# A change to a kernel

A Trainium2 kernel in raw Bass. Each change is traced through the code before it is run; then its result is given, and at the end why.

## The inputs

From the reference program:

~~~python
kernel_name = 'mk_sandwich_d1_jaxref_r8_12d6d6'
~~~

The reference program's inputs, by name, type and shape:

~~~text
L0_attn_x: float32 [32, 256, 128]
L0_attn_A_param: float32 [128]
L0_attn_B_vec: float32 [128]
L0_attn_C_vec: float32 [128]
L0_attn_D_vec: float32 [128]
L0_attn_W_proj: float32 [128, 128]
L0_attn_b_proj: float32 [128]
L0_attn_gamma: float32 [128]
L0_attn_beta: float32 [128]
L0_ffn_W_r: float32 [128, 128]
L0_ffn_W_k: float32 [128, 128]
L0_ffn_W_v: float32 [128, 128]
L0_ffn_mu_r: float32 [128]
L0_ffn_mu_k: float32 [128]
~~~

## The kernel

This version passes the check below.

~~~python
import concourse.bass as bass
from concourse import mybir
from contextlib import ExitStack
P = 128
SEQ = 256
HALF = 4
TILES = 2 * HALF
HW = HALF * P
GW = TILES * P
EPS = 1e-5
def sandwich(nc, x, A_param, B_vec, C_vec, D_vec, W_proj, b_proj, gamma, beta, W_r, W_k, W_v, mu_r, mu_k, out):
    fp32 = mybir.dt.float32
    ALU = mybir.AluOpType
    ACT = mybir.ActivationFunctionType
    AX = mybir.AxisListType.X
    tokens = x.shape[0] * x.shape[1]
    GROUPS = tokens // GW
    LAST = GROUPS - 1
    x_dram = x.rearrange("b l c -> (b l) c").rearrange("(n p) c -> p n c", p=P)
    out_dram = out.rearrange("b l c -> (b l) c").rearrange("(n p) c -> p n c", p=P)
    def column(v):
        return v.rearrange("(p a) -> p a", a=1)
    ctx = ExitStack()
    with ctx:
        def sb(name, *shape):
            return ctx.enter_context(nc.sbuf_tensor(name, [P, *shape], fp32))
        def pb(name):
            return ctx.enter_context(nc.psum_tensor(name, [P, HW], fp32))
        def sem(name):
            return ctx.enter_context(nc.semaphore(name))
        ident = sb("ident", P)
        prefix_ones = sb("prefix_ones", SEQ)
        neg_half = sb("neg_half", TILES)
        eps_tile = sb("eps_tile", TILES)
        a_col = sb("a_col", 1)
        b_col = sb("b_col", 1)
        c_col = sb("c_col", 1)
        d_col = sb("d_col", 1)
        bias_col = sb("bias_col", 1)
        bias_row = sb("bias_row", P)
        gamma_row = sb("gamma_row", P)
        beta_row = sb("beta_row", P)
        mu_rows = sb("mu_rows", 2, P)
        w_rk = sb("w_rk", 2, P)
        w_pv = sb("w_pv", 2, P)
        a_pow = sb("a_pow", 1, 8)
        pow_up = sb("pow_up", SEQ)
        pow_down = sb("pow_down", SEQ)
        pow_token = sb("pow_token", 2, P)
        mixed = sb("mixed", 4, P)
        mixed_T = sb("mixed_T", 4, P)
        pv_T = sb("pv_T", 2, P)
        sums = sb("sums", 8)
        x_all = sb("x_all", GROUPS * GW)
        xn = [sb(f"xn{h}", HW) for h in range(2)]
        xn_pow = [sb(f"xn_pow{h}", HW) for h in range(2)]
        xnT = [sb(f"xnT{h}", HW) for h in range(2)]
        conv_scaled = [sb(f"conv_scaled{h}", HW) for h in range(2)]
        conv = [sb(f"conv{h}", HW) for h in range(2)]
        gelu = [sb(f"gelu{h}", HW) for h in range(2)]
        y = [sb(f"y{h}", HW) for h in range(2)]
        ts_ = [sb(f"t_scaled{h}", HW) for h in range(2)]
        tsT = [sb(f"tsT{h}", 2, SEQ + 1) for h in range(2)]
        k_act = [sb(f"k_act{h}", HW) for h in range(2)]
        tanh = [sb(f"tanh{h}", HW) for h in range(2)]
        f = [sb(f"f{h}", HW) for h in range(2)]
        junk = sb("junk", GW)
        def stats(name):
            return {"raw": sb(f"{name}_raw", TILES, 6),
                    **{k: sb(f"{name}_{k}", TILES) for k in ("diff", "m2", "sq", "msum", "negmean", "ve", "r")}}
        Sx, Sy, St, Sf = (stats(n) for n in ("sx", "sy", "st", "sf"))
        z_var = sb("z_var", TILES)
        z_ve = sb("z_ve", TILES)
        z_r = sb("z_r", TILES)
        x_bias = sb("x_bias", TILES)
        y_shift = sb("y_shift", TILES)
        t_shift = sb("t_shift", TILES)
        f_shift = sb("f_shift", TILES)
        out_bias = sb("out_bias", TILES)
        ps_xT, ps_prefix, ps_z0, ps_z1, ps_tT, ps_k, ps_r, ps_v = (
            pb(n) for n in ("ps_xT", "ps_prefix", "ps_z0", "ps_z1", "ps_tT", "ps_k", "ps_r", "ps_v"))
        ps_z = [ps_z0, ps_z1]
        s_vecs, s_rows, s_wts = sem("vecs_loaded"), sem("rows_loaded"), sem("weights_loaded")
        s_const, s_A, s_pow, s_chain = sem("constants"), sem("A_ready"), sem("powers_ready"), sem("setup_chain")
        s_mixed, s_setupT, s_ready = sem("mixed_ready"), sem("setup_transposed"), sem("weights_ready")
        s_bias, s_filled = sem("bias_ready"), sem("filled")
        s_x0, s_x1, s_xrest = sem("x0_loaded"), sem("x1_loaded"), sem("x_rest_loaded")
        x_stats, x_moments, x_scale = sem("x_stats"), sem("x_moments"), sem("x_scale")
        xn_ready, xn_pow_ready, xT_ready, xT_copied = (sem(n) for n in (
            "xn_ready", "xn_pow_ready", "xT_ready", "xT_copied"))
        prefix_ready, scaled_ready, conv_ready, gelu_ready = (sem(n) for n in (
            "prefix_ready", "scaled_ready", "conv_ready", "gelu_ready"))
        z_ready, y_scaled, y_ready = sem("z_ready"), sem("y_scaled"), sem("y_ready")
        z_squares, z_scale = sem("z_squares"), sem("z_scale")
        y_stats, y_moments, y_scale, t_ready = (sem(n) for n in ("y_stats", "y_moments", "y_scale", "t_ready"))
        t_stats, t_moments, t_scale = sem("t_stats"), sem("t_moments"), sem("t_scale")
        ts_ready, tT_ready, tT_copied = sem("ts_ready"), sem("tT_ready"), sem("tT_copied")
        k_ready, r_ready, relu_done, k_act_ready, tanh_done, v_ready, f_ready = (sem(n) for n in (
            "k_ready", "r_ready", "relu_done", "k_act_ready", "tanh_done", "v_ready", "f_ready"))
        f_stats, f_moments, f_scale = sem("f_stats"), sem("f_moments"), sem("f_scale")
        out_partial, out_ready, stored = sem("out_partial"), sem("out_ready"), sem("stored")
        pc = {n: sem(f"pool_{n}") for n in ("x", "z", "y", "t", "f", "f_shift")}
        dc = {n: (sem(f"dve_{n}_diff"), sem(f"dve_{n}_sq")) for n in ("x", "y", "t", "f")}
        block = ctx.enter_context(nc.Block())
        def tile(t, j):
            return t[:, j * P:(j + 1) * P]
        def xa(g, j, n=1):
            return x_all[:, bass.ds(g * GW + j * P, n * P)]
        def later(eng, s, value, g):
            if not isinstance(g, int) or value > 0:
                eng.wait_ge(s, value)
        @block.sync
        def _(sp):
            sp.dma_start(x_all[:, 0:GW].rearrange("p (n c) -> p n c", c=P), x_dram[:, 0:TILES, :]).then_inc(s_x0, 16)
            sp.dma_start(x_all[:, GW:2 * GW].rearrange("p (n c) -> p n c", c=P),
                         x_dram[:, TILES:2 * TILES, :]).then_inc(s_x1, 16)
            with sp.Fori(2, GROUPS) as g:
                sp.dma_start(x_all[:, bass.ds(g * GW, GW)].rearrange("p (n c) -> p n c", c=P),
                             x_dram[:, bass.ds(g * TILES, TILES), :]).then_inc(s_xrest, 16)
            with sp.Fori(0, GROUPS) as g:
                sp.wait_ge(out_ready, g + 1)
                sp.dma_start(out_dram[:, bass.ds(g * TILES, TILES), :],
                             x_all[:, bass.ds(g * GW, GW)].rearrange("p (n c) -> p n c", c=P)).then_inc(stored, 16)
            sp.wait_ge(stored, 16 * GROUPS)
        @block.gpsimd
        def _(pool):
            g_ = nc.gpsimd
            g_.memset(ident[:], 0.0).then_inc(s_filled, 1)
            g_.memset(prefix_ones[:], 1.0).then_inc(s_filled, 1)
            g_.memset(neg_half[:], -0.5)
            g_.memset(eps_tile[:], EPS)
            for h in range(2):
                g_.memset(tsT[h][:, :, 0:1], 0.0)
            pool.wait_ge(s_filled, 2)
            g_.affine_select(out=ident[:], in_=ident[:], compare_op=ALU.not_equal, fill=1.0, base=0,
                             pattern=[[-1, P]], channel_multiplier=1)
            g_.affine_select(out=prefix_ones[:], in_=prefix_ones[:], compare_op=ALU.is_ge, fill=0.0, base=0,
                             pattern=[[1, SEQ]], channel_multiplier=-1).then_inc(s_const, 1)
            def inverse_std(s, done, g):
                g_.tensor_tensor(s["r"][:], s["ve"][:], neg_half[:], ALU.pow).then_inc(done, 1)
                g_.tensor_scalar(s["negmean"][:], s["msum"][:], -0.5, None, ALU.mult).then_inc(done, 1)
                pool.wait_ge(done, 2 * g + 2)
            def pre_scale(g):
                pool.wait_ge(x_moments, g + 1)
                later(pool, xn_ready, 2 * g, g)
                inverse_std(Sx, pc["x"], g)
                g_.tensor_tensor(x_bias[:], Sx["negmean"][:], Sx["r"][:], ALU.mult).then_inc(x_scale, 1)
            def xn_times_pow(g, h):
                n = 2 * g + h
                pool.wait_ge(xn_ready, n + 1)
                later(pool, prefix_ready, n - 1, g)
                g_.tensor_tensor(xn_pow[h][:].rearrange("p (q l) -> p q l", l=SEQ),
                                 xn[h][:].rearrange("p (q l) -> p q l", l=SEQ),
                                 pow_token[:].rearrange("p j c -> p (j c)")[:, None, :].to_broadcast([P, 2, SEQ]),
                                 ALU.mult).then_inc(xn_pow_ready, 1)
            def z_scale_of(g):
                pool.wait_ge(z_squares, g + 1)
                later(pool, y_scaled, 2 * g, g)
                g_.tensor_tensor(z_ve[:], z_var[:], eps_tile[:], ALU.add).then_inc(pc["z"], 1)
                pool.wait_ge(pc["z"], g + 1)
                g_.tensor_tensor(z_r[:], z_ve[:], neg_half[:], ALU.pow).then_inc(z_scale, 1)
            def add_beta(g, h):
                pool.wait_ge(y_scaled, 2 * g + h + 1)
                yv = y[h][:].rearrange("p (j c) -> p j c", c=P)
                g_.tensor_tensor(yv, yv, beta_row[:, None, :].to_broadcast([P, HALF, P]), ALU.add).then_inc(y_ready, 1)
            def y_scale_of(g):
                pool.wait_ge(y_moments, g + 1)
                later(pool, t_ready, g, g)
                inverse_std(Sy, pc["y"], g)
                g_.tensor_tensor(y_shift[:], Sy["negmean"][:], Sy["r"][:], ALU.mult).then_inc(y_scale, 1)
            def t_scale_of(g):
                pool.wait_ge(t_moments, g + 1)
                later(pool, f_scale, g, g)
                later(pool, ts_ready, 2 * g, g)
                g_.tensor_tensor(St["r"][:], St["ve"][:], neg_half[:], ALU.pow).then_inc(t_scale, 1)
                g_.tensor_copy(t_shift[:], y_shift[:]).then_inc(pc["t"], 1)
            def f_scale_of(g):
                pool.wait_ge(f_moments, g + 1)
                inverse_std(Sf, pc["f"], g)
                g_.tensor_tensor(f_shift[:], Sf["negmean"][:], Sf["r"][:], ALU.mult).then_inc(pc["f_shift"], 1)
                later(pool, out_ready, g, g)
                pool.wait_ge(pc["t"], g + 1)
                pool.wait_ge(pc["f_shift"], g + 1)
                g_.tensor_tensor(out_bias[:], f_shift[:], t_shift[:], ALU.add).then_inc(f_scale, 1)
            def body(g, pre=True, mid=True, back=True, tail=True):
                if tail:
                    f_scale_of(g - 2)
                if back:
                    t_scale_of(g - 1)
                if mid:
                    z_scale_of(g)
                if pre:
                    pre_scale(g + 1)
                if mid:
                    add_beta(g, 0)
                    add_beta(g, 1)
                if pre:
                    xn_times_pow(g + 1, 0)
                if mid:
                    y_scale_of(g)
                if pre:
                    xn_times_pow(g + 1, 1)
            pool.wait_ge(s_const, 1)
            pre_scale(0)
            pool.wait_ge(s_pow, 1)
            xn_times_pow(0, 0)
            xn_times_pow(0, 1)
            pool.wait_ge(s_rows, 16 * 5)
            body(0, back=False, tail=False)
            body(1, tail=False)
            body(2)
            with pool.Fori(3, LAST) as g:
                body(g)
            body(LAST, pre=False)
            body(GROUPS, pre=False, mid=False)
            body(GROUPS + 1, pre=False, mid=False, back=False)
        @block.scalar
        def _(act):
            a_ = nc.scalar
            for dst, src in ((a_col, A_param), (b_col, B_vec), (c_col, C_vec), (d_col, D_vec), (bias_col, b_proj)):
                act.dma_start(dst[:], column(src)).then_inc(s_vecs, 16)
            for i, w in enumerate((W_proj, W_v)):
                act.dma_start(w_pv[:, i, :], w).then_inc(s_wts, 16)
            for i, w in enumerate((W_r, W_k)):
                act.dma_start(w_rk[:, i, :], w).then_inc(s_wts, 16)
            for dst, src in ((mu_rows[:, 0, :], mu_r), (mu_rows[:, 1, :], mu_k), (bias_row[:], b_proj),
                             (gamma_row[:], gamma), (beta_row[:], beta)):
                act.dma_start(dst, src.partition_broadcast(P)).then_inc(s_rows, 16)
            act.wait_ge(s_vecs, 16 * 5)
            a_.activation(a_pow[:, 0, 0:1], a_col[:], ACT.Sigmoid).then_inc(s_A, 1)
            def normalise(g, h):
                n = 2 * g + h
                act.wait_ge(x_scale, g + 1)
                later(act, xT_ready, n - 1, g)
                later(act, xn_pow_ready, n - 1, g)
                for j in range(HALF):
                    k = h * HALF + j
                    last = a_.activation(tile(xn[h], j), xa(g, k), ACT.Identity, bias=x_bias[:, k:k + 1],
                                         scale=Sx["r"][:, k:k + 1])
                last.then_inc(xn_ready, 1)
            def copy_xT(g, h):
                n = 2 * g + h
                act.wait_ge(xT_ready, n + 1)
                later(act, z_ready, n - 1, g)
                a_.activation(xnT[h][:], ps_xT[:], ACT.Identity, bias=bias_col[:]).then_inc(xT_copied, 1)
            def gelu_of(g, h):
                n = 2 * g + h
                act.wait_ge(conv_ready, n + 1)
                later(act, z_ready, n - 1, g)
                a_.activation(gelu[h][:], conv[h][:], ACT.Gelu).then_inc(gelu_ready, 1)
            def square_z(g):
                later(act, z_scale, g, g)
                for h in range(2):
                    act.wait_ge(z_ready, 2 * g + h + 1)
                    for j in range(HALF):
                        k = h * HALF + j
                        last = a_.activation(tile(junk, k), tile(ps_z[h], j), ACT.Square, scale=float(P) ** -0.5,
                                             accum_out=z_var[:, k:k + 1])
                last.then_inc(z_squares, 1)
            def finish(g):
                act.wait_ge(out_partial, g + 1)
                for k in range(TILES):
                    last = a_.activation(xa(g, k), xa(g, k), ACT.Identity, bias=out_bias[:, k:k + 1])
                last.then_inc(out_ready, 1)
            def copy_tT(g, h):
                n = 2 * g + h
                act.wait_ge(tT_ready, n + 1)
                later(act, r_ready, n - 1, g)
                a_.activation(tsT[h][:, :, 1:SEQ + 1], ps_tT[:].rearrange("p (q l) -> p q l", l=SEQ),
                              ACT.Copy).then_inc(tT_copied, 1)
            def relu_k(g, h):
                n = 2 * g + h
                act.wait_ge(k_ready, n + 1)
                later(act, v_ready, n - 1, g)
                a_.activation(k_act[h][:], ps_k[:], ACT.Relu).then_inc(relu_done, 1)
            def square_k(g, h):
                act.wait_ge(relu_done, 2 * g + h + 1)
                a_.activation(k_act[h][:], k_act[h][:], ACT.Square).then_inc(k_act_ready, 1)
            def tanh_r(g, h):
                n = 2 * g + h
                act.wait_ge(r_ready, n + 1)
                later(act, f_ready, n - 1, g)
                a_.activation(tanh[h][:], ps_r[:], ACT.Tanh, scale=0.5).then_inc(tanh_done, 1)
            def body(g, pre=True, mid=True, back=True, tail=True):
                if mid:
                    copy_xT(g, 0)
                    gelu_of(g, 0)
                    copy_xT(g, 1)
                    gelu_of(g, 1)
                    square_z(g)
                if back:
                    copy_tT(g - 1, 0)
                    copy_tT(g - 1, 1)
                if pre:
                    normalise(g + 1, 0)
                if back:
                    relu_k(g - 1, 0)
                    tanh_r(g - 1, 0)
                    square_k(g - 1, 0)
                if pre:
                    normalise(g + 1, 1)
                if back:
                    relu_k(g - 1, 1)
                    tanh_r(g - 1, 1)
                    square_k(g - 1, 1)
                if tail:
                    finish(g - 2)
            normalise(0, 0)
            normalise(0, 1)
            act.wait_ge(s_bias, 1)
            body(0, back=False, tail=False)
            body(1, tail=False)
            body(2)
            with act.Fori(3, LAST) as g:
                body(g)
            body(LAST, pre=False)
            body(GROUPS, pre=False, mid=False)
            body(GROUPS + 1, pre=False, mid=False, back=False)
        @block.vector
        def _(dve):
            v_ = nc.vector
            link_count = [0]
            def link(ins):
                link_count[0] += 1
                ins.then_inc(s_chain, 1)
                dve.wait_ge(s_chain, link_count[0])
            def moments(s, name, g, source, stats_done, moments_done, used, ready=None):
                for k in range(TILES):
                    if ready is not None and k % HALF == 0:
                        dve.wait_ge(ready, 2 * g + k // HALF + 1)
                    last = v_.bn_stats(s["raw"][:, k, :], source(k))
                last.then_inc(stats_done, 1)
                join(s, name, g, stats_done, moments_done, used)
            def join(s, name, g, stats_done, moments_done, used, eps=EPS):
                even_mean, even_m2, odd_mean, odd_m2 = (s["raw"][:, :, c] for c in (1, 2, 4, 5))
                dve.wait_ge(stats_done, g + 1)
                later(dve, used, g, g)
                v_.tensor_tensor(s["diff"][:], even_mean, odd_mean, ALU.subtract).then_inc(dc[name][0], 1)
                v_.tensor_tensor(s["msum"][:], even_mean, odd_mean, ALU.add)
                v_.scalar_tensor_tensor(s["m2"][:], even_m2, P * eps, odd_m2, ALU.add, ALU.add)
                dve.wait_ge(dc[name][0], g + 1)
                v_.scalar_tensor_tensor(s["sq"][:], s["diff"][:], 0.25, s["diff"][:], ALU.mult,
                                        ALU.mult).then_inc(dc[name][1], 1)
                dve.wait_ge(dc[name][1], g + 1)
                v_.scalar_tensor_tensor(s["ve"][:], s["m2"][:], 1.0 / P, s["sq"][:], ALU.mult,
                                        ALU.add).then_inc(moments_done, 1)
            def pre_moments(g):
                if isinstance(g, int) and g < 2:
                    dve.wait_ge((s_x0, s_x1)[g], 16)
                else:
                    dve.wait_ge(s_xrest, 16 * (GROUPS - 2))
                moments(Sx, "x", g, lambda k: xa(g, k), x_stats, x_moments, x_scale)
            def convolve(g, h):
                n = 2 * g + h
                dve.wait_ge(prefix_ready, n + 1)
                v_.tensor_tensor(conv_scaled[h][:].rearrange("p (q l) -> p q l", l=SEQ),
                                 ps_prefix[:].rearrange("p (q l) -> p q l", l=SEQ),
                                 pow_down[:, None, :].to_broadcast([P, 2, SEQ]), ALU.mult).then_inc(scaled_ready, 1)
                dve.wait_ge(scaled_ready, n + 1)
                dve.wait_ge(xT_copied, n + 1)
                later(dve, gelu_ready, n - 1, g)
                v_.scalar_tensor_tensor(conv[h][:], ps_xT[:], d_col[:], conv_scaled[h][:], ALU.mult,
                                        ALU.add).then_inc(conv_ready, 1)
            def scale_z(g, h):
                dve.wait_ge(z_scale, g + 1)
                for j in range(HALF):
                    k = h * HALF + j
                    last = v_.scalar_tensor_tensor(tile(y[h], j), tile(ps_z[h], j), z_r[:, k:k + 1], gamma_row[:],
                                                   ALU.mult, ALU.mult)
                last.then_inc(y_scaled, 1)
            def residual(g):
                dve.wait_ge(y_scale, g + 1)
                for k in range(TILES):
                    last = v_.scalar_tensor_tensor(xa(g, k), tile(y[k // HALF], k % HALF), Sy["r"][:, k:k + 1],
                                                   xa(g, k), ALU.mult, ALU.add)
                last.then_inc(t_ready, 1)
            def scale_t(g, h):
                n = 2 * g + h
                dve.wait_ge(t_scale, g + 1)
                later(dve, tT_ready, n - 1, g)
                v_.tensor_tensor(ts_[h][:].rearrange("p (j c) -> p j c", c=P),
                                 xa(g, h * HALF, HALF).rearrange("p (j c) -> p j c", c=P),
                                 St["r"][:, h * HALF:(h + 1) * HALF, None].to_broadcast([P, HALF, P]),
                                 ALU.mult).then_inc(ts_ready, 1)
            def gate(g, h):
                n = 2 * g + h
                later(dve, out_partial, g, g)
                dve.wait_ge(v_ready, n + 1)
                dve.wait_ge(tanh_done, n + 1)
                v_.scalar_tensor_tensor(f[h][:], tanh[h][:], 1.0, ps_v[:], ALU.add, ALU.mult).then_inc(f_ready, 1)
            def gate_stats(g, h):
                dve.wait_ge(f_ready, 2 * g + h + 1)
                for j in range(HALF):
                    last = v_.bn_stats(Sf["raw"][:, h * HALF + j, :], tile(f[h], j))
                if h == 1:
                    last.then_inc(f_stats, 1)
                    join(Sf, "f", g, f_stats, f_moments, f_scale, 4 * EPS)
            def add_f(g):
                dve.wait_ge(f_scale, g + 1)
                for k in range(TILES):
                    last = v_.scalar_tensor_tensor(xa(g, k), tile(f[k // HALF], k % HALF), Sf["r"][:, k:k + 1],
                                                   xa(g, k), ALU.mult, ALU.add)
                last.then_inc(out_partial, 1)
            def body(g, pre=True, mid=True, back=True, tail=True):
                if mid:
                    convolve(g, 0)
                if tail:
                    gate(g - 2, 1)
                    gate_stats(g - 2, 1)
                if mid:
                    convolve(g, 1)
                if back:
                    dve.wait_ge(t_ready, g)
                    moments(St, "t", g - 1, lambda k: xa(g - 1, k), t_stats, t_moments, t_scale)
                if pre:
                    pre_moments(g + 1)
                if back:
                    scale_t(g - 1, 0)
                    scale_t(g - 1, 1)
                if tail:
                    add_f(g - 2)
                if mid:
                    scale_z(g, 0)
                    scale_z(g, 1)
                    moments(Sy, "y", g, lambda k: tile(y[k // HALF], k % HALF), y_stats, y_moments, y_scale, y_ready)
                if back:
                    gate(g - 1, 0)
                    gate_stats(g - 1, 0)
                if mid:
                    residual(g)
            pre_moments(0)
            dve.wait_ge(s_vecs, 16 * 5)
            v_.memset(pow_up[:, 0:1], 1.0)
            link(v_.tensor_tensor(pow_down[:, SEQ - 1:SEQ], c_col[:], b_col[:], ALU.mult))
            dve.wait_ge(s_A, 1)
            for k in range(8):
                n = 1 << k
                power = a_pow[:, 0, k:k + 1]
                v_.tensor_scalar(pow_up[:, n:2 * n], pow_up[:, 0:n], power, None, ALU.mult)
                step = v_.tensor_scalar(pow_down[:, SEQ - 2 * n:SEQ - n], pow_down[:, SEQ - n:SEQ], power, None,
                                        ALU.mult)
                if k < 7:
                    step = v_.tensor_tensor(a_pow[:, 0, k + 1:k + 2], power, power, ALU.mult)
                link(step)
            v_.tensor_copy(sums[:, 7:8], pow_up[:, 0:1]).then_inc(s_mixed, 1)
            dve.wait_ge(s_rows, 16 * 5)
            link(v_.reduce_sum(sums[:, 4:5], bias_row[:], axis=AX))
            link(v_.tensor_scalar(sums[:, 5:6], sums[:, 4:5], 1.0 / P, None, ALU.mult))
            v_.tensor_scalar(bias_col[:], bias_col[:], sums[:, 5:6], None, ALU.subtract).then_inc(s_bias, 1)
            dve.wait_ge(s_wts, 16 * 4)
            mixed_pairs = mixed[:].rearrange("p (w m) c -> p w m c", m=2)
            link(v_.tensor_tensor(mixed_pairs[:, :, 0, :], w_rk[:], mu_rows[:], ALU.mult))
            link(v_.tensor_tensor(mixed_pairs[:, :, 1, :], w_rk[:], mixed_pairs[:, :, 0, :], ALU.subtract))
            link(v_.reduce_sum(sums[:, 0:4], mixed[:], axis=AX))
            link(v_.tensor_scalar(sums[:, 0:4], sums[:, 0:4], 1.0 / P, None, ALU.mult))
            v_.tensor_tensor(mixed[:], mixed[:], sums[:, 0:4, None].to_broadcast([P, 4, P]),
                             ALU.subtract).then_inc(s_mixed, 1)
            dve.wait_ge(s_setupT, 1)
            v_.tensor_copy(pow_token[:].rearrange("p j c -> p (j c)"), ps_v[:, 0:SEQ]).then_inc(s_pow, 1)
            dve.wait_ge(s_setupT, 2)
            link(v_.reduce_sum(sums[:, 4:5], ps_k[:, 0:P], axis=AX))
            link(v_.tensor_scalar(sums[:, 5:6], sums[:, 4:5], 1.0 / P, None, ALU.mult))
            v_.tensor_scalar(pv_T[:, 0, :], ps_k[:, 0:P], sums[:, 5:6], None, ALU.subtract)
            v_.tensor_copy(pv_T[:, 1, :], ps_k[:, P:2 * P])
            dve.wait_ge(s_setupT, 3)
            v_.tensor_copy(mixed_T[:].rearrange("p w c -> p (w c)"), ps_r[:]).then_inc(s_ready, 1)
            body(0, back=False, tail=False)
            body(1, tail=False)
            body(2)
            with dve.Fori(3, LAST) as g:
                body(g)
            body(LAST, pre=False)
            body(GROUPS, pre=False, mid=False)
            body(GROUPS + 1, pre=False, mid=False, back=False)
        @block.tensor
        def _(pe):
            t_ = nc.tensor
            pe.wait_ge(s_const, 1)
            pe.wait_ge(s_mixed, 1)
            for j in range(2):
                last = t_.transpose(ps_v[:, j * P:(j + 1) * P], pow_up[:, j * P:(j + 1) * P], ident[:])
            last.then_inc(s_setupT, 1)
            pe.wait_ge(s_wts, 16 * 4)
            for j in range(2):
                last = t_.transpose(ps_k[:, j * P:(j + 1) * P], w_pv[:, j, :], ident[:])
            last.then_inc(s_setupT, 1)
            pe.wait_ge(s_mixed, 2)
            for j in range(4):
                last = t_.transpose(ps_r[:, j * P:(j + 1) * P], mixed[:, j, :], ident[:])
            last.then_inc(s_setupT, 1)
            def transpose_xn(g, h):
                n = 2 * g + h
                pe.wait_ge(xn_ready, n + 1)
                later(pe, conv_ready, n, g)
                for j in range(HALF):
                    last = t_.transpose(tile(ps_xT, j), tile(xn[h], j), ident[:])
                last.then_inc(xT_ready, 1)
            def prefix_sum(g, h):
                n = 2 * g + h
                pe.wait_ge(xn_pow_ready, n + 1)
                later(pe, scaled_ready, n, g)
                for q in range(2):
                    t_.matmul(ps_prefix[:, q * SEQ:(q + 1) * SEQ], tile(xn_pow[h], 2 * q), prefix_ones[:],
                              start=True, stop=False)
                    last = t_.matmul(ps_prefix[:, q * SEQ + P:(q + 1) * SEQ], tile(xn_pow[h], 2 * q + 1),
                                     prefix_ones[:, 0:P], start=False, stop=True)
                last.then_inc(prefix_ready, 1)
            def project(g, h):
                n = 2 * g + h
                pe.wait_ge(gelu_ready, n + 1)
                pe.wait_ge(xT_copied, n + 1)
                later(pe, y_scaled, n - 1, g)
                for j in range(HALF):
                    t_.matmul(tile(ps_z[h], j), tile(gelu[h], j), pv_T[:, 0, :], start=True, stop=False)
                    last = t_.matmul(tile(ps_z[h], j), tile(xnT[h], j), ident[:], is_transpose=True,
                                     start=False, stop=True)
                last.then_inc(z_ready, 1)
            def transpose_t(g, h):
                n = 2 * g + h
                pe.wait_ge(ts_ready, n + 1)
                later(pe, tT_copied, n, g)
                for j in range(HALF):
                    last = t_.transpose(tile(ps_tT, j), tile(ts_[h], j), ident[:])
                last.then_inc(tT_ready, 1)
            def keys(g, h):
                n = 2 * g + h
                pe.wait_ge(tT_copied, n + 1)
                later(pe, relu_done, n, g)
                k_out = ps_k[:].rearrange("p (q l) -> p q l", l=SEQ)
                t_.matmul(k_out, mixed_T[:, 2, :], tsT[h][:, :, 1:SEQ + 1], start=True, stop=False)
                t_.matmul(k_out, mixed_T[:, 3, :], tsT[h][:, :, 0:SEQ], start=False, stop=True).then_inc(k_ready, 1)
            def gates(g, h):
                n = 2 * g + h
                later(pe, tanh_done, n, g)
                for j in range(HALF):
                    q, l = j // 2, (j % 2) * P
                    t_.matmul(tile(ps_r, j), tsT[h][:, q, l + 1:l + 1 + P], mixed_T[:, 0, :], start=True, stop=False)
                    last = t_.matmul(tile(ps_r, j), tsT[h][:, q, l:l + P], mixed_T[:, 1, :], start=False, stop=True)
                last.then_inc(r_ready, 1)
            def values(g, h):
                n = 2 * g + h
                pe.wait_ge(k_act_ready, n + 1)
                later(pe, f_ready, n, g)
                for j in range(HALF):
                    last = t_.matmul(tile(ps_v, j), tile(k_act[h], j), pv_T[:, 1, :], start=True, stop=True)
                last.then_inc(v_ready, 1)
            def body(g, pre=True, mid=True, back=True):
                if mid:
                    transpose_xn(g, 1)
                    prefix_sum(g, 1)
                    project(g, 0)
                    project(g, 1)
                if back:
                    transpose_t(g - 1, 0)
                    keys(g - 1, 0)
                    transpose_t(g - 1, 1)
                    gates(g - 1, 0)
                    keys(g - 1, 1)
                    values(g - 1, 0)
                    gates(g - 1, 1)
                    values(g - 1, 1)
                if pre:
                    transpose_xn(g + 1, 0)
                    prefix_sum(g + 1, 0)
            pe.wait_ge(s_ready, 1)
            transpose_xn(0, 0)
            prefix_sum(0, 0)
            body(0, back=False)
            body(1)
            body(2)
            with pe.Fori(3, LAST) as g:
                body(g)
            body(LAST, pre=False)
            body(GROUPS, pre=False, mid=False)
_INS = ["x", "A_param", "B_vec", "C_vec", "D_vec", "W_proj", "b_proj", "gamma", "beta",
        "W_r", "W_k", "W_v", "mu_r", "mu_k"]
def kernel(**inputs):
    import numpy as _np
    import concourse.bacc as _bacc
    from concourse import mybir as _mybir
    from concourse.bass_utils import run_bass_kernel_spmd as _run
    nc = _bacc.Bacc("TRN2", target_bir_lowering=False, num_devices=1)
    arrays, args = {}, []
    for i, name in enumerate(_INS):
        a = _np.ascontiguousarray(inputs[("L0_attn_" if i < 9 else "L0_ffn_") + name])
        arrays[f"in_{name}"] = a
        args.append(nc.dram_tensor(f"in_{name}", a.shape, _mybir.dt.from_np(a.dtype), kind="ExternalInput").ap())
    shape = inputs["L0_attn_x"].shape
    args.append(nc.dram_tensor("out_x", shape, _mybir.dt.float32, kind="ExternalOutput").ap())
    sandwich(nc, *args)
    return _run(nc, [arrays], core_ids=[0]).results[0]["out_x"]
~~~

## The check

Each version is built for the chip and then run in the instruction-level simulator with its race detector on. The run must end, and the outputs must be finite and agree with the reference within bounds. A version can fail by a data race, a semaphore race, a deadlock, NaN or inf, wrong values, a read of memory that it has not written, or a refusal by the build. The simulator fills memory that was never written with NaN and refuses most reads of bytes that still belong to an earlier tile.

## Change 1, to the kernel above

~~~diff
--- before.py
+++ after.py
@@ -73,8 +73,8 @@
         z_ve = sb("z_ve", TILES)
         z_r = sb("z_r", TILES)
         x_bias = sb("x_bias", TILES)
-        y_shift = sb("y_shift", TILES)
         t_shift = sb("t_shift", TILES)
+        t_shift_older = sb("t_shift_older", TILES)
         f_shift = sb("f_shift", TILES)
         out_bias = sb("out_bias", TILES)
         ps_xT, ps_prefix, ps_z0, ps_z1, ps_tT, ps_k, ps_r, ps_v = (
@@ -98,8 +98,9 @@
         k_ready, r_ready, relu_done, k_act_ready, tanh_done, v_ready, f_ready = (sem(n) for n in (
             "k_ready", "r_ready", "relu_done", "k_act_ready", "tanh_done", "v_ready", "f_ready"))
         f_stats, f_moments, f_scale = sem("f_stats"), sem("f_moments"), sem("f_scale")
-        out_partial, out_ready, stored = sem("out_partial"), sem("out_ready"), sem("stored")
-        pc = {n: sem(f"pool_{n}") for n in ("x", "z", "y", "t", "f", "f_shift")}
+        f_scaled, out_ready = sem("f_scaled"), sem("out_ready")
+        stored = sem("stored")
+        pc = {n: sem(f"pool_{n}") for n in ("x", "z", "y", "t", "older", "f", "f_shift")}
         dc = {n: (sem(f"dve_{n}_diff"), sem(f"dve_{n}_sq")) for n in ("x", "y", "t", "f")}
         block = ctx.enter_context(nc.Block())
         def tile(t, j):
@@ -118,7 +119,7 @@
                 sp.dma_start(x_all[:, bass.ds(g * GW, GW)].rearrange("p (n c) -> p n c", c=P),
                              x_dram[:, bass.ds(g * TILES, TILES), :]).then_inc(s_xrest, 16)
             with sp.Fori(0, GROUPS) as g:
-                sp.wait_ge(out_ready, g + 1)
+                sp.wait_ge(out_ready, 2 * g + 2)
                 sp.dma_start(out_dram[:, bass.ds(g * TILES, TILES), :],
                              x_all[:, bass.ds(g * GW, GW)].rearrange("p (n c) -> p n c", c=P)).then_inc(stored, 16)
             sp.wait_ge(stored, 16 * GROUPS)
@@ -129,6 +130,7 @@
             g_.memset(prefix_ones[:], 1.0).then_inc(s_filled, 1)
             g_.memset(neg_half[:], -0.5)
             g_.memset(eps_tile[:], EPS)
+            g_.memset(t_shift[:], 0.0)
             for h in range(2):
                 g_.memset(tsT[h][:, :, 0:1], 0.0)
             pool.wait_ge(s_filled, 2)
@@ -166,25 +168,37 @@
             def y_scale_of(g):
                 pool.wait_ge(y_moments, g + 1)
                 later(pool, t_ready, g, g)
-                inverse_std(Sy, pc["y"], g)
-                g_.tensor_tensor(y_shift[:], Sy["negmean"][:], Sy["r"][:], ALU.mult).then_inc(y_scale, 1)
+                g_.tensor_tensor(Sy["r"][:], Sy["ve"][:], neg_half[:], ALU.pow).then_inc(y_scale, 1)
+                g_.tensor_scalar(Sy["negmean"][:], Sy["msum"][:], -0.5, None, ALU.mult).then_inc(pc["y"], 1)
             def t_scale_of(g):
                 pool.wait_ge(t_moments, g + 1)
-                later(pool, f_scale, g, g)
+                later(pool, pc["t"], g, g)
+                later(pool, f_scale, g - 1, g)
                 later(pool, ts_ready, 2 * g, g)
                 g_.tensor_tensor(St["r"][:], St["ve"][:], neg_half[:], ALU.pow).then_inc(t_scale, 1)
-                g_.tensor_copy(t_shift[:], y_shift[:]).then_inc(pc["t"], 1)
-            def f_scale_of(g):
+                g_.tensor_copy(t_shift_older[:], t_shift[:]).then_inc(pc["older"], 1)
+                pool.wait_ge(pc["y"], g + 1)
+                pool.wait_ge(pc["older"], g + 1)
+                g_.tensor_tensor(t_shift[:], Sy["negmean"][:], Sy["r"][:], ALU.mult).then_inc(pc["t"], 1)
+            def f_scale_of(g, shift, written):
                 pool.wait_ge(f_moments, g + 1)
+                later(pool, f_scaled, 2 * g, g)
                 inverse_std(Sf, pc["f"], g)
                 g_.tensor_tensor(f_shift[:], Sf["negmean"][:], Sf["r"][:], ALU.mult).then_inc(pc["f_shift"], 1)
-                later(pool, out_ready, g, g)
-                pool.wait_ge(pc["t"], g + 1)
+                pool.wait_ge(pc[written[0]], g + written[1])
                 pool.wait_ge(pc["f_shift"], g + 1)
-                g_.tensor_tensor(out_bias[:], f_shift[:], t_shift[:], ALU.add).then_inc(f_scale, 1)
-            def body(g, pre=True, mid=True, back=True, tail=True):
-                if tail:
-                    f_scale_of(g - 2)
+                g_.tensor_tensor(out_bias[:], f_shift[:], shift[:], ALU.add).then_inc(f_scale, 1)
+            def add_f(g, h):
+                pool.wait_ge(s_const, 1)
+                pool.wait_ge(f_scaled, 2 * g + h + 1)
+                g_.tensor_tensor(xa(g, h * HALF, HALF), f[h][:], xa(g, h * HALF, HALF),
+                                 ALU.add).then_inc(out_ready, 1)
+            def body(g, pre=True, mid=True, back=True, tail=True, last=True):
+                if back:
+                    y_scale_of(g - 1)
+                if last:
+                    add_f(g - 3, 0)
+                    add_f(g - 3, 1)
                 if back:
                     t_scale_of(g - 1)
                 if mid:
@@ -196,24 +210,26 @@
                     add_beta(g, 1)
                 if pre:
                     xn_times_pow(g + 1, 0)
-                if mid:
-                    y_scale_of(g)
-                if pre:
                     xn_times_pow(g + 1, 1)
+                if tail and back:
+                    f_scale_of(g - 2, t_shift_older, ("older", 2))
+                elif tail:
+                    f_scale_of(g - 2, t_shift, ("t", 1))
             pool.wait_ge(s_const, 1)
             pre_scale(0)
             pool.wait_ge(s_pow, 1)
             xn_times_pow(0, 0)
             xn_times_pow(0, 1)
             pool.wait_ge(s_rows, 16 * 5)
-            body(0, back=False, tail=False)
-            body(1, tail=False)
-            body(2)
+            body(0, back=False, tail=False, last=False)
+            body(1, tail=False, last=False)
+            body(2, last=False)
             with pool.Fori(3, LAST) as g:
                 body(g)
             body(LAST, pre=False)
             body(GROUPS, pre=False, mid=False)
             body(GROUPS + 1, pre=False, mid=False, back=False)
+            body(GROUPS + 2, pre=False, mid=False, back=False, tail=False)
         @block.scalar
         def _(act):
             a_ = nc.scalar
@@ -257,11 +273,20 @@
                         last = a_.activation(tile(junk, k), tile(ps_z[h], j), ACT.Square, scale=float(P) ** -0.5,
                                              accum_out=z_var[:, k:k + 1])
                 last.then_inc(z_squares, 1)
-            def finish(g):
-                act.wait_ge(out_partial, g + 1)
-                for k in range(TILES):
-                    last = a_.activation(xa(g, k), xa(g, k), ACT.Identity, bias=out_bias[:, k:k + 1])
-                last.then_inc(out_ready, 1)
+            def scale_f(g, h):
+                act.wait_ge(f_scale, g + 1)
+                for j in range(HALF):
+                    k = h * HALF + j
+                    last = a_.activation(tile(f[h], j), tile(f[h], j), ACT.Identity, bias=out_bias[:, k:k + 1],
+                                         scale=Sf["r"][:, k:k + 1])
+                last.then_inc(f_scaled, 1)
+            def scale_t(g, h):
+                act.wait_ge(t_scale, g + 1)
+                later(act, tT_ready, 2 * g + h - 1, g)
+                for j in range(HALF):
+                    k = h * HALF + j
+                    last = a_.activation(tile(ts_[h], j), xa(g, k), ACT.Copy, scale=St["r"][:, k:k + 1])
+                last.then_inc(ts_ready, 1)
             def copy_tT(g, h):
                 n = 2 * g + h
                 act.wait_ge(tT_ready, n + 1)
@@ -281,41 +306,50 @@
                 act.wait_ge(r_ready, n + 1)
                 later(act, f_ready, n - 1, g)
                 a_.activation(tanh[h][:], ps_r[:], ACT.Tanh, scale=0.5).then_inc(tanh_done, 1)
-            def body(g, pre=True, mid=True, back=True, tail=True):
-                if mid:
-                    copy_xT(g, 0)
+            def body(g, pre=True, mid=True, back=True, tail=True, last=True):
+                if mid:
                     gelu_of(g, 0)
                     copy_xT(g, 1)
+                if last:
+                    scale_f(g - 3, 0)
+                if mid:
                     gelu_of(g, 1)
+                if last:
+                    scale_f(g - 3, 1)
+                if mid:
                     square_z(g)
                 if back:
+                    scale_t(g - 1, 0)
+                    scale_t(g - 1, 1)
                     copy_tT(g - 1, 0)
                     copy_tT(g - 1, 1)
                 if pre:
                     normalise(g + 1, 0)
                 if back:
                     relu_k(g - 1, 0)
-                    tanh_r(g - 1, 0)
                     square_k(g - 1, 0)
                 if pre:
                     normalise(g + 1, 1)
                 if back:
+                    tanh_r(g - 1, 0)
                     relu_k(g - 1, 1)
+                    square_k(g - 1, 1)
                     tanh_r(g - 1, 1)
-                    square_k(g - 1, 1)
-                if tail:
-                    finish(g - 2)
+                if pre:
+                    copy_xT(g + 1, 0)
             normalise(0, 0)
             normalise(0, 1)
             act.wait_ge(s_bias, 1)
-            body(0, back=False, tail=False)
-            body(1, tail=False)
-            body(2)
+            copy_xT(0, 0)
+            body(0, back=False, tail=False, last=False)
+            body(1, tail=False, last=False)
+            body(2, last=False)
             with act.Fori(3, LAST) as g:
                 body(g)
             body(LAST, pre=False)
             body(GROUPS, pre=False, mid=False)
             body(GROUPS + 1, pre=False, mid=False, back=False)
+            body(GROUPS + 2, pre=False, mid=False, back=False, tail=False)
         @block.vector
         def _(dve):
             v_ = nc.vector
@@ -374,17 +408,9 @@
                     last = v_.scalar_tensor_tensor(xa(g, k), tile(y[k // HALF], k % HALF), Sy["r"][:, k:k + 1],
                                                    xa(g, k), ALU.mult, ALU.add)
                 last.then_inc(t_ready, 1)
-            def scale_t(g, h):
-                n = 2 * g + h
-                dve.wait_ge(t_scale, g + 1)
-                later(dve, tT_ready, n - 1, g)
-                v_.tensor_tensor(ts_[h][:].rearrange("p (j c) -> p j c", c=P),
-                                 xa(g, h * HALF, HALF).rearrange("p (j c) -> p j c", c=P),
-                                 St["r"][:, h * HALF:(h + 1) * HALF, None].to_broadcast([P, HALF, P]),
-                                 ALU.mult).then_inc(ts_ready, 1)
             def gate(g, h):
                 n = 2 * g + h
-                later(dve, out_partial, g, g)
+                later(dve, out_ready, n - 1, g)
                 dve.wait_ge(v_ready, n + 1)
                 dve.wait_ge(tanh_done, n + 1)
                 v_.scalar_tensor_tensor(f[h][:], tanh[h][:], 1.0, ps_v[:], ALU.add, ALU.mult).then_inc(f_ready, 1)
@@ -395,39 +421,30 @@
                 if h == 1:
                     last.then_inc(f_stats, 1)
                     join(Sf, "f", g, f_stats, f_moments, f_scale, 4 * EPS)
-            def add_f(g):
-                dve.wait_ge(f_scale, g + 1)
-                for k in range(TILES):
-                    last = v_.scalar_tensor_tensor(xa(g, k), tile(f[k // HALF], k % HALF), Sf["r"][:, k:k + 1],
-                                                   xa(g, k), ALU.mult, ALU.add)
-                last.then_inc(out_partial, 1)
-            def body(g, pre=True, mid=True, back=True, tail=True):
+            def body(g, pre=True, mid=True, back=True, tail=True, last=True):
                 if mid:
                     convolve(g, 0)
+                if back:
+                    residual(g - 1)
+                if mid:
+                    convolve(g, 1)
+                if back:
+                    dve.wait_ge(s_A, 1)
+                    dve.wait_ge(t_ready, g)
+                    moments(St, "t", g - 1, lambda k: xa(g - 1, k), t_stats, t_moments, t_scale)
+                if tail:
+                    gate(g - 2, 0)
+                    gate_stats(g - 2, 0)
+                if pre:
+                    pre_moments(g + 1)
+                if mid:
+                    scale_z(g, 0)
+                    scale_z(g, 1)
                 if tail:
                     gate(g - 2, 1)
                     gate_stats(g - 2, 1)
                 if mid:
-                    convolve(g, 1)
-                if back:
-                    dve.wait_ge(t_ready, g)
-                    moments(St, "t", g - 1, lambda k: xa(g - 1, k), t_stats, t_moments, t_scale)
-                if pre:
-                    pre_moments(g + 1)
-                if back:
-                    scale_t(g - 1, 0)
-                    scale_t(g - 1, 1)
-                if tail:
-                    add_f(g - 2)
-                if mid:
-                    scale_z(g, 0)
-                    scale_z(g, 1)
                     moments(Sy, "y", g, lambda k: tile(y[k // HALF], k % HALF), y_stats, y_moments, y_scale, y_ready)
-                if back:
-                    gate(g - 1, 0)
-                    gate_stats(g - 1, 0)
-                if mid:
-                    residual(g)
             pre_moments(0)
             dve.wait_ge(s_vecs, 16 * 5)
             v_.memset(pow_up[:, 0:1], 1.0)
@@ -464,14 +481,15 @@
             v_.tensor_copy(pv_T[:, 1, :], ps_k[:, P:2 * P])
             dve.wait_ge(s_setupT, 3)
             v_.tensor_copy(mixed_T[:].rearrange("p w c -> p (w c)"), ps_r[:]).then_inc(s_ready, 1)
-            body(0, back=False, tail=False)
-            body(1, tail=False)
-            body(2)
+            body(0, back=False, tail=False, last=False)
+            body(1, tail=False, last=False)
+            body(2, last=False)
             with dve.Fori(3, LAST) as g:
                 body(g)
             body(LAST, pre=False)
             body(GROUPS, pre=False, mid=False)
             body(GROUPS + 1, pre=False, mid=False, back=False)
+            body(GROUPS + 2, pre=False, mid=False, back=False, tail=False)
         @block.tensor
         def _(pe):
             t_ = nc.tensor
@@ -552,8 +570,8 @@
                     project(g, 1)
                 if back:
                     transpose_t(g - 1, 0)
+                    transpose_t(g - 1, 1)
                     keys(g - 1, 0)
-                    transpose_t(g - 1, 1)
                     gates(g - 1, 0)
                     keys(g - 1, 1)
                     values(g - 1, 0)
~~~

### Trace

1. The diff in order.
 - Buffers: `y_shift` goes and `t_shift_older` comes. Semaphores: `out_partial` goes; `f_scaled` and `pool_older` come.
 - SP waits `out_ready` at 2g+2 instead of g+1.
 - Pool: `t_shift` gets a memset. `y_scale_of` increments `y_scale` at the power, then writes `negmean`. `t_scale_of` saves the old shift and writes the new one. `f_scale_of` takes a shift. `add_f` runs on Pool per half. The body is reordered with a third lag, `last`.
 - ACT: `finish` goes; `scale_f` and `scale_t` come. `copy_xT(g+1,0)` ends the body.
 - DVE: `scale_t` and `add_f` go. `residual(g-1)` moves into body g+1 of its group. `gate(.,0)` moves from `back` (g-1) to `tail` (g-2).
 - PE: `transpose_t(g-1,1)` moves before `keys(g-1,0)`; nothing else changes.

2. Does Pool's early `y_scale` increment expose `Sy["msum"]`? `negmean` reads it after the increment, and the DVE join of the next group waits `y_scale >= g`. For g=1 that join also follows bn_stats waits on `y_ready` 3 and 4. Those come from `add_beta(1,.)`, issued on Pool after `negmean` of group 0. GpSimd is FIFO per Q7 core, and these elementwise operations keep each core on its own partitions, so the overwrite follows the read.

3. `t_shift_older` is first written by the `tensor_copy` in `t_scale_of(0)`, whose source `t_shift` was memset at the start. `t_shift` then waits for `pool_y >= 1` and `pool_older >= 1`. For f group g-2, body g reads the older shift after `pool_older >= g`; at that point `t_scale_of(g-1)` has moved the shift of g-2 into it. In body GROUPS+1 no `t_scale_of` runs, so `t_shift` itself holds the shift of GROUPS-1, with `pool_t >= GROUPS`. The values line up.

4. Output: `scale_f` computes f*r + bias, and Pool adds it to `xa`. Two increments per group match SP's 2g+2. All operands are SBUF, so Pool may touch them. `f[h]` is protected by `later(dve, out_ready, n - 1, g)`: for n=2, `out_ready >= 1` means `add_f(0,0)` is complete; for n=3, 2 means `add_f(0,1)`. This closes.

5. ACT `scale_t(0,h)` waits `t_scale >= 1`, and `ts_` reuse waits for the previous same-half transpose: n=2 needs `tT_ready >= 1`. Two transposes in a row on PE: `transpose_t(0,1)` waits `tT_copied >= 1`, which ACT supplies by `copy_tT(0,0)` after both `scale_t`. `copy_tT(0,1)` then waits for the second transpose. No loop there.

6. Now the moved `gate`. On PE, `values(g,h)` has `later(pe, f_ready, n, g)` with n=2g+h, because both halves write the single bank set of `ps_v`. The counts of `f_ready` come from `gate(g,h)`, which brings it to 2g+h+1. `values(0,0)` has value 0 and skips the wait. `values(0,1)` has value 1, so it needs `gate(0,0)`.

7. Where is `gate(0,0)` issued? DVE body 0: `tail=False`. DVE body 1: `body(1, tail=False, last=False)`, so no gate. Its `back` part now holds `residual(0)` and the moments of t only. DVE body 2: `if tail: gate(g - 2, 0)` gives `gate(0,0)`, after `convolve(2,0)`, `residual(1)`, `convolve(2,1)` and the moments of t for group 1.

8. What does `convolve(2,0)` need? `dve.wait_ge(prefix_ready, n + 1)` with n=4, so `prefix_ready >= 5`. Increments of `prefix_ready` on PE: `prefix_sum(0,0)` before the bodies →1; body 0: `(0,1)` →2, `(1,0)` →3; body 1: `(1,1)` →4, and `prefix_sum(2,0)` →5 in its final `if pre`.

9. PE body 1 in order: transposes and prefix of (1,1), project twice, `transpose_t(0,0)`, `transpose_t(0,1)`, `keys(0,0)`, `gates(0,0)`, `keys(0,1)`, `values(0,0)`, `gates(0,1)`, `values(0,1)`, then `transpose_xn(2,0)` and `prefix_sum(2,0)`. So the fifth prefix increment stands behind `values(0,1)`, whose sequencer wait is `f_ready >= 1`.

10. Could the wait be met another way? Only `gate` increments `f_ready`, and the only `gate` calls are under `tail`. DVE is a strict FIFO and its wait stands in program order, so `gate(0,0)` cannot pass `convolve(2,0)`. A PE wait likewise holds what follows it; the Trainium skill on TensorE permits only weight loads to be pulled ahead and keeps matmuls in program order, so `prefix_sum(2,0)` cannot pass either. The cycle is: PE `values(0,1)` → DVE `gate(0,0)` → DVE `convolve(2,0)` → PE `prefix_sum(2,0)` → PE `values(0,1)`.

11. Did the old code escape it? There `gate(g - 1, 0)` sat in the `back` part of the same DVE body: in body 1, `gate(0,0)` needed only `v_ready >= 1` and `tanh_done >= 1`, which PE and ACT body 1 supply before `values(0,1)`. The cycle is thus new, and the PE hunk does not move `values(g-1,1)` or the prefix.

12. Does execution get that far? Body 1 on DVE: `convolve(1,0)` has `prefix_ready` 3, `residual(0)` has `y_scale` 1 from Pool's first act of body 1, `convolve(1,1)` has 4, and `scale_z(1)` gets `z_scale` 2 after ACT's `square_z(1)`. ACT reaches `square_k(0,0)` and `tanh_r(0,0)`, so `values(0,0)` and `gates(0,1)` run. ACT then completes half 1 and stops at `copy_xT(2,0)`, needing `xT_ready >= 5`. Pool finishes `xn_times_pow(2,.)` at most and stops in body 2 at `t_scale_of(1)` or before. SP waits `out_ready >= 2` and never gets it.

13. Anything earlier? `xnT[0]` reuse in `copy_xT(1,0)` waits `z_ready >= 1`; between `residual(0)` and `scale_z(1)` DVE waits `t_ready >= 1`, and `scale_t` reads `xa(0)` only after the t statistics. No race stands out in bodies 0 and 1. The stop is met on every schedule, in the first trip with a `back` part, before any output is stored. The forecast is a deadlock.

Verdict before the run: it deadlocks (chance of passing: 2 in 100).

### Result

The version deadlocked.

~~~text
DeadlockException: Deadlock detected!
simulate(): machine quiescent with 22 timeline(s) still parked — deadlock:
  Core 0: DVE waits for PE, PE waits for DVE.
  The program has branches, so an instruction said to be still to come may never run.
  Core 0: DVE is stuck at I-1173 (TensorTensor, kernel.py:390): prefix_ready (Sem122) is 4 and must be >= 5. PE I-1862 (Matmult, kernel.py:523) would add 1, but comes 13 instructions after I-1847, where PE is stuck; 5 more instructions would add to it.
  Core 0: PE is stuck at I-1847 (Matmult, kernel.py:563): f_ready (Sem147) is 0 and must be >= 1. DVE I-1214 (TensorScalarPtr, kernel.py:416) would add 1, but comes 30 instructions after I-1173, where DVE is stuck; 9 more instructions would add to it.
  Core 0: SP is stuck at I-2236 (FusedRegOps, just before kernel.py:123): out_ready (Sem152) is 0 and must be >= 2. PL I-236 (TensorTensor, kernel.py:194) would add 1, but comes 31 instructions after I-182, where PL is stuck; 9 more instructions would add to it.
  Core 0: ACT is stuck at I-532 (Eve
~~~

## Trying a fix

Steps 6 to 10 found this fault. DVE I-1173 is `convolve(2,0)`, with `prefix_ready` 4 of 5; PE I-1847 is `values(0,1)`, with `f_ready` 0 of 1. SP's `out_ready` 0 of 2 follows from it. The ACT line is cut. `values(.,1)` must lag like `gate(.,0)`.

~~~diff
--- before.py
+++ after.py
@@ -563,5 +563,5 @@
                     last = t_.matmul(tile(ps_v, j), tile(k_act[h], j), pv_T[:, 1, :], start=True, stop=True)
                 last.then_inc(v_ready, 1)
-            def body(g, pre=True, mid=True, back=True):
+            def body(g, pre=True, mid=True, back=True, tail=True):
                 if mid:
                     transpose_xn(g, 1)
@@ -569,4 +569,6 @@
                     project(g, 0)
                     project(g, 1)
+                if tail:
+                    values(g - 2, 1)
                 if back:
                     transpose_t(g - 1, 0)
@@ -577,5 +579,4 @@
                     values(g - 1, 0)
                     gates(g - 1, 1)
-                    values(g - 1, 1)
                 if pre:
                     transpose_xn(g + 1, 0)
@@ -584,6 +585,6 @@
             transpose_xn(0, 0)
             prefix_sum(0, 0)
-            body(0, back=False)
-            body(1)
+            body(0, back=False, tail=False)
+            body(1, tail=False)
             body(2)
             with pe.Fori(3, LAST) as g:
@@ -591,4 +592,5 @@
             body(LAST, pre=False)
             body(GROUPS, pre=False, mid=False)
+            body(GROUPS + 1, pre=False, mid=False, back=False)
 _INS = ["x", "A_param", "B_vec", "C_vec", "D_vec", "W_proj", "b_proj", "gamma", "beta",
         "W_r", "W_k", "W_v", "mu_r", "mu_k"]
~~~

`values(g-2,1)` now follows `prefix_sum(g,1)` and both projections, so DVE reaches `gate(g-2,0)` after both `convolve` calls. `values(g-1,0)` still comes later, keeping the `v_ready` and `f_ready` counts in order; `relu_k(g-1,1)` finds `v_ready` at 2g-2. The added PE body `GROUPS + 1` issues the last half. The main risk is a race in the reordered Pool or ACT work that the deadlock hid; the waits traced cover each reuse, so a pass is likely. Chance of passing: 85 in 100.

The patched version passed the check.

The run confirms that the ring is gone and that no second fault shows in the simulator; the patched version was not run on a chip. The patch cures the fault: no wait is loosened, and `gate(g - 2, 0)` stays where the change put it. It gives up the place of `values(g - 1, 1)` beside the other half: that call now stands one PE body later, behind the projections of group `g + 1`. No hunk was tested alone.

## Why change 1 failed

Each of the two waits needed an increment issued behind the other, and neither queue lets the later work pass. Before the change, `gate(g - 1, 0)` stood in the same DVE body as the PE body that issued `values(g - 1, 1)`, so the release of `ps_v` that `values(g - 1, 1)` waits for did not depend on `prefix_sum(g + 1, 0)`. A chip would hang too (not run): the Trainium skill on TensorE says matmuls keep program order and VectorE is strict FIFO.

The trace in hindsight. Steps 7 to 10 decided it, and they hold: the place of `gate(0,0)`, the count of `prefix_ready` and the ring are as the message gives them. The SP wait of step 12 is confirmed as well.

Step 12 leaves the Pool stop loose, "at `t_scale_of(1)` or before". By the code, `y_scale_of(1)` can run, and `t_scale_of(1)` lacks `t_moments >= 2`.

Steps 2 to 5 argue that other risks are closed, which the failing run did not reach in full. The patched version keeps that code and passed.

To carry over. When an instruction whose increment another queue waits for is moved later on its own queue, list what now stands before it. Check that the waiting instruction does not stand before anything those instructions need, directly or through other queues.
